# A change to a kernel

A Trainium2 kernel in Tile for eight cores. Each change is traced through the code before it is run; then its result is given, and at the end why.

## The inputs

From the reference program:

~~~python
kernel_name = 'mk_adj_ffn_d1_adj_256_03cdb2'
~~~

The reference program's inputs, by name, type and shape, before any split over the cores:

~~~text
x: bfloat16 [4096, 256]
adj: bfloat16 [4096, 4096]
L0_gnn_W: bfloat16 [256, 256]
L0_gnn_a: bfloat16 [512, 1]
L0_gnn_w_ih: bfloat16 [768, 256]
L0_gnn_w_hh: bfloat16 [768, 256]
L0_gnn_b_ih: bfloat16 [768]
L0_gnn_b_hh: bfloat16 [768]
L0_ffn_gate_w: bfloat16 [256, 16]
L0_ffn_gate_b: bfloat16 [16]
L0_ffn_w1: bfloat16 [16, 256, 512]
L0_ffn_w2: bfloat16 [16, 256, 512]
L0_ffn_w3: bfloat16 [16, 512, 256]
~~~

## The kernel

This version passes the check below. Parts that the changes do not touch are left out, as marked.

~~~python
from contextlib import ExitStack
import concourse.tile as tile
import concourse.bass as bass
from concourse.libnrt import PhysicalAddress, get_dma_mask_from_physical, logical_to_physical_core_id
from concourse import mybir
from concourse import dve_ops
from concourse.masks import make_identity
BF = mybir.dt.bfloat16
F16 = mybir.dt.float16
F32 = mybir.dt.float32
I32 = mybir.dt.int32
U32 = mybir.dt.uint32
ALU = mybir.AluOpType
AF = mybir.ActivationFunctionType
ET = mybir.EngineType
AX = mybir.AxisListType
SH = ("core_a", "core_b", "hbm")
GROUPS = [list(range(8))]
SYNC = mybir.DependencyInfo(mybir.DependencyClass.Sync, mybir.DependencyReason.DATA)
class Plan:
    def __init__(self, start, gap):
        self.ops, self.last_w, self.readers, self.t0, self.gap = [], {}, {}, start, gap
    def add(self, eng, dur, fn, r=(), w=(), at=0.0, bias=0.0):
        i = len(self.ops)
        deps = set()
        for k in r:
            if k in self.last_w:
                deps.add(self.last_w[k])
        for k in w:
            if k in self.last_w:
                deps.add(self.last_w[k])
            deps.update(self.readers.get(k, ()))
        for k in r:
            self.readers.setdefault(k, []).append(i)
        for k in w:
            self.last_w[k] = i
            self.readers[k] = []
        deps.discard(i)
        self.ops.append((eng, dur, fn, sorted(deps), at, bias))
    def issue(self):
        n = len(self.ops)
        rank = [0.0] * n
        for i in range(n - 1, -1, -1):
            eng, dur, fn, deps, at, bias = self.ops[i]
            rank[i] = max(rank[i] + dur, bias)
            for d in deps:
# ... lines 47 to 50 left out
        while left:
            best = None
            for i in left:
                eng, dur, fn, deps, at, bias = self.ops[i]
                if any(done[d] is None for d in deps):
                    continue
                ready = max([self.t0, at] + [done[d] + self.gap for d in deps])
                b = max(ready, free.get(eng, self.t0))
                key = (b, -rank[i], i)
# ... lines 60 to 67 left out
def input_shard_spec():
    return {"x": (SH, None), "adj": (SH, None)}
def kernel(tc, ins, outs):
    nc = tc.nc
    V, A, PE, GP, SP = nc.vector, nc.scalar, nc.tensor, nc.gpsimd, nc.sync
    T4 = range(4)
    def spool(name):
        return tc.sbuf_pool(name=name, bufs=1, reuse_waits="tile")
    chain = []
    def big_dma(out, in_, depth, after=None):
        i = SP.dma_start(out=out, in_=in_)
        if after is not None:
            tc.add_manual_dep(i.ins, after.ins.name, SYNC, reason="behind the exchange")
        if len(chain) >= depth:
            tc.add_manual_dep(i.ins, chain[-depth].ins.name, SYNC, reason="bounded queue")
        chain.append(i)
        return i
    with ExitStack() as top:
        P = top.enter_context(spool("P"))
        psum = top.enter_context(tc.psum_pool(name="ps", bufs=1))
        bk = [psum.tile([128, 512], F32, name="bk%d" % i) for i in range(8)]
        def bb(i):
            return bk[i][:].bitcast(BF)
        xt = P.tile([128, 4, 256], BF, name="xt")
        SP.dma_start(out=xt[:, :, 0:256], in_=ins["x"].rearrange("(t p) d -> p t d", p=128))
        Wt = P.tile([128, 2, 256], BF, name="Wt")
        A.dma_start(out=Wt[:], in_=ins["L0_gnn_W"].rearrange("(k p) f -> p k f", p=128))
        ar = P.tile([4, 128], BF, name="ar")
        SP.dma_start(out=ar[:], in_=ins["L0_gnn_a"].rearrange("(c p) o -> c (p o)", p=128))
        zc = P.tile([128, 1], F32, name="zc")
        V.memset(zc[:], 0.0)
        wrm = P.tile([128, 1], F32, name="wrm")
        A.activation(out=wrm[:], in_=zc[:], func=AF.Exp)
        idb = P.tile([128, 128], BF, name="idb")
        make_identity(nc, idb[:])
        onesb = P.tile([128, 128], BF, name="onesb")
        V.memset(onesb[:], 1.0)
        onesf = P.tile([128, 128], F32, name="onesf")
        V.memset(onesf[:], 1.0)
        mhalf = P.tile([128, 4], F32, name="mhalf")
        V.memset(mhalf[:], -0.5)
        idf = P.tile([128, 128], F32, name="idf")
        V.tensor_copy(idf[:], idb[:])
        tri = P.tile([128, 128], BF, name="tri")
        u16 = P.tile([16, 4, 16], F32, name="u16")
        iota = P.tile([128, 1024], F16, name="iota")
        iot4 = P.tile([128, 4, 16], F32, name="iot4")
        Crz = P.tile([7, 512], BF, name="Crz")
        Cn = P.tile([7, 256], BF, name="Cn")
        Bn = P.tile([2, 256], BF, name="Bn")
        GP.affine_select(out=tri[:], in_=onesb[:], pattern=[[1, 128]], compare_op=ALU.is_gt, fill=0.0, base=0, channel_multiplier=-1)
        GP.affine_select(out=u16[:], in_=onesf[0:16, 0:64].rearrange("p (t e) -> p t e", t=4), pattern=[[0, 4], [1, 16]], compare_op=ALU.is_gt, fill=0.0, base=0, channel_multiplier=-1)
        GP.iota(iota[:], pattern=[[1, 1024]], base=0, channel_multiplier=0, allow_small_or_imprecise_dtypes=True)
        GP.iota(iot4[:], pattern=[[0, 4], [1, 16]], base=0, channel_multiplier=0, allow_small_or_imprecise_dtypes=True)
        e7 = P.tile([128, 7], BF, name="e7")
        V.memset(e7[:], 0.0)
        V.memset(e7[:, 2:5], 1.0)
        selA = P.tile([1, 7], BF, name="selA")
        selB = P.tile([1, 7], BF, name="selB")
        V.memset(selA[:], 0.0)
        V.memset(selA[:, 0:2], 1.0)
        V.memset(selB[:], 0.0)
        V.memset(selB[:, 5:7], 1.0)
        bih = P.tile([1, 768], BF, name="bih")
        bhh = P.tile([1, 768], BF, name="bhh")
        beta = P.tile([7, 1], F32, name="beta")
        V.tensor_scalar(out=beta[:], in0=idf[0:7, 3:4], scalar1=-2.0, scalar2=1.0, op0=ALU.mult, op1=ALU.add)
        xTb = P.tile([128, 2, 512], BF, name="xTb")
        r7 = P.tile([7, 512], BF, name="r7")
        mv = P.tile([128, 4, 2], F32, name="mv")
        std = P.tile([128, 4], F32, name="std")
        rstd = P.tile([128, 4], F32, name="rstd")
        hrs = P.tile([128, 4], F32, name="hrs")
        h32 = P.tile([128, 4, 256], F32, name="h32")
        wcT = P.tile([128, 2, 768], BF, name="wcT")
        whhT = P.tile([128, 2, 768], BF, name="whhT")
        ghn = P.tile([128, 4, 256], F32, name="ghn")
        x1 = P.tile([128, 4, 256], F32, name="x1")
        hp = P.tile([128, 4, 256], BF, name="hp")
        gwf = P.tile([128, 2, 16], F32, name="gwf")
        gbf = P.tile([128, 16], F32, name="gbf")
        cgf = P.tile([128, 16], F32, name="cgf")
        gb = P.tile([128, 16], BF, name="gb")
        gw = P.tile([128, 2, 16], BF, name="gw")
        t8 = P.tile([128, 4, 8], F32, name="t8")
        i8 = P.tile([128, 4, 8], U32, name="i8")
        xnb = P.tile([128, 4, 256], BF, name="xnb")
        NE1 = 9
        wts = {}
        fl = P.tile([1, 2], F32, name="fl")
        fli = P.tile([1, 1], I32, name="fli")
        flo = P.tile([1, 8], F32, name="flo")
        fla = P.tile([1, 8, 8], F32, name="fla")
        def load_expert(pool, e):
            a1 = pool.tile([128, 2, 512], BF, name="w1_%d" % e)
            a2 = pool.tile([128, 2, 512], BF, name="w2_%d" % e)
            a3 = pool.tile([128, 4, 256], BF, name="w3_%d" % e)
            big_dma(a1[:], ins["L0_ffn_w1"][e].rearrange("(k p) h -> p k h", p=128), 4)
            big_dma(a2[:], ins["L0_ffn_w2"][e].rearrange("(k p) h -> p k h", p=128), 4)
            big_dma(a3[:], ins["L0_ffn_w3"][e].rearrange("(k p) o -> p k o", p=128), 4)
            wts[e] = (a1, a2, a3)
        ALLM = {ET.PE, ET.Activation, ET.DVE, ET.Pool, ET.SP}
        with spool("Aa") as S, tc.manual_schedule(engines=ALLM):
            dall = P.tile([32, 512], F32, name="dall")
            xall = P.tile([128, 8, 4, 260], BF, name="xall")
            dl = S.tile([4, 512], F32, name="dl")
            wih = S.tile([128, 6, 256], BF, name="wih")
            whh = S.tile([128, 6, 256], BF, name="whh")
            wihT = S.tile([128, 2, 768], BF, name="wihT")
            adjp = {}
            def load_adj(c, after=None):
                adjp[c] = S.tile([128, 4, 512], BF, name="adjp", tag="adjp", bufs=5)
                return big_dma(adjp[c][:], ins["adj"].rearrange("(t p) j -> p t j", p=128)[:, :, c * 512:(c + 1) * 512], 2, after)
            SP.dma_start(out=bhh[:], in_=ins["L0_gnn_b_hh"].rearrange("(o f) -> o f", o=1))
            SP.dma_start(out=bih[:], in_=ins["L0_gnn_b_ih"].rearrange("(o f) -> o f", o=1))
            big_dma(whh[:], ins["L0_gnn_w_hh"].rearrange("(c p) d -> p c d", p=128), 2)
            coll = tc.collective(replica_groups=GROUPS, shared_outs=[dall[:], xall[:]], sems=3)
# ... lines 185 to 187 left out
            def fill(n, b=7):
                for _ in range(n):
                    PE.matmul(bk[b][:, 0:128], lhsT=onesb[:], rhs=onesb[:], start=True, stop=True)
            for q in range(8):
                PE.matmul(bk[6 + q // 4][:, (q % 4) * 128:(q % 4 + 1) * 128], lhsT=onesb[:], rhs=onesb[:], start=True, stop=True)
            fill(10)
            for k in range(2):
# ... lines 195 to 200 left out
            st = S.tile([128, 4, 6], F32, name="st")
# ... lines 202 to 205 left out
            ve = S.tile([128, 4], F32, name="ve")
            V.tensor_scalar(out=ve[:], in0=mv[:, :, 1], scalar1=1e-5, scalar2=None, op0=ALU.add)
            GP.tensor_tensor(out=rstd[:], in0=ve[:], in1=mhalf[:], op=ALU.pow)
            WT = S.tile([128, 2, 2, 128], BF, name="WT")
            acol = S.tile([128, 4], BF, name="acol")
# ... lines 211 to 219 left out
            M7 = S.tile([128, 4, 7], BF, name="M7")
            nm = S.tile([128, 4, 1], F32, name="nm")
            V.tensor_scalar(out=nm[:], in0=mv[:, :, 0:1], scalar1=-1.0, scalar2=None, op0=ALU.mult)
            V.tensor_copy(M7[:, :, 2:4], nm[:].broadcast_to([128, 4, 2]))
            wax = S.tile([128, 2, 4], BF, name="wax")
            pwv = psm[:, 0:4].rearrange("p (k o) -> p k o", k=2)
            V.tensor_copy(wax[:, :, 0:2], pwv)
            V.tensor_tensor(out=wax[:, :, 2:4], in0=pwv, in1=wax[:, :, 0:2], op=ALU.subtract)
            V.tensor_tensor(out=M7[:, :, 4:5], in0=nm[:], in1=M7[:, :, 2:3], op=ALU.subtract)
            V.tensor_tensor(out=std[:], in0=ve[:], in1=rstd[:], op=ALU.mult)
            stdv = std[:].rearrange("p (t o) -> p t o", o=1)
            V.tensor_copy(M7[:, :, 0:1], stdv)
            V.tensor_tensor(out=M7[:, :, 1:2], in0=stdv, in1=M7[:, :, 0:1], op=ALU.subtract)
            GP.tensor_copy(M7[:, :, 5:7], M7[:, :, 0:2])
            for k in range(2):
                for c in range(6):
                    PE.transpose(bb(4 + k)[:, c * 128:(c + 1) * 128], whh[:, c, k * 128:(k + 1) * 128], idb[:])
            for q, col in enumerate((rstd[:], std[:], nm[:, :, 0])):
                PE.transpose(bk[1][0:4, (q + 1) * 128:(q + 2) * 128], col, idf[:])
            A.activation(out=dl[:, 128:512], in_=bk[1][0:4, 128:512], func=AF.Copy)
            for k in range(2):
                A.activation(out=whhT[:, k, :], in_=bb(4 + k)[:, 0:768], func=AF.Copy)
            q4 = [(kd, h) for kd in range(2) for h in range(2)]
            for (kd, h) in q4:
                PE.matmul(psm[:, 16:18], lhsT=onesb[:], rhs=wax[:, kd, 2 * h:2 * h + 2], start=(kd + h == 0), stop=(kd + h == 2))
            for t in T4:
                for (kd, h) in q4:
                    PE.matmul(psm[:, 32 + t * 2:34 + t * 2], lhsT=xTb[:, kd, t * 128:(t + 1) * 128], rhs=wax[:, kd, 2 * h:2 * h + 2], start=(kd + h == 0), stop=(kd + h == 2))
            mc = S.tile([128, 4, 2], F32, name="mc")
            V.tensor_tensor(out=mc[:], in0=mv[:, :, 0:1].broadcast_to([128, 4, 2]), in1=psm[:, 16:18].rearrange("p (t o) -> p t o", t=1).broadcast_to([128, 4, 2]), op=ALU.mult)
            sd = P.tile([128, 4, 2], F32, name="sd")
            V.tensor_tensor(out=mc[:], in0=psm[:, 32:40].rearrange("p (t o) -> p t o", t=4), in1=mc[:], op=ALU.subtract)
            rstv = rstd[:].rearrange("p (t o) -> p t o", o=1)
            V.tensor_tensor(out=sd[:], in0=mc[:], in1=rstv.broadcast_to([128, 4, 2]), op=ALU.mult)
            crt = {}
            def corr_a(ps_ap, n):
                crt[n] = S.tile([7, n], BF, name="crt%d" % n)
                A.activation(out=crt[n][:], in_=ps_ap, func=AF.Copy, scale=beta[:])
            def corr_v(ps_ap, n, dst):
                V.scalar_tensor_tensor(out=dst, in0=ps_ap, scalar=idf[0:7, 3:4], in1=crt[n][:], op0=ALU.mult, op1=ALU.add)
            PE.transpose(bk[1][0:4, 0:128], sd[:, :, 1], idf[:])
            ready = V.tensor_copy(dl[:, 0:128], bk[1][0:4, 0:128])
            inc = cc.remote_dma_broadcast_einops(dall[:], dl[:], remote_sem=dsem, repeat="R p f -> S (R p) f")
            load_adj(0, after=ready)
            V.tensor_scalar(out=hrs[:], in0=rstd[:], scalar1=0.5, scalar2=None, op0=ALU.mult)
            dgs = S.tile([128, 4, 128], F32, name="dgs")
            for t in T4:
                V.tensor_scalar(out=dgs[:, t, :], in0=idf[:], scalar1=sd[:, t, 0:1], scalar2=None, op0=ALU.mult)
            masks = {}
            turn2 = [0]
            def tbank():
                turn2[0] += 1
                return bb(4 + turn2[0] % 2)
            def mask_t(g):
                c = g // 2
                masks[g] = pt = tbank()
                for jj in range(2):
                    for ti in T4:
                        lo = ((g % 2) * 2 + jj) * 128
                        PE.transpose(pt[:, jj * 512 + ti * 128: jj * 512 + ti * 128 + 128], adjp[c][:, ti, lo:lo + 128], idb[:])
            def mask_e(g):
                mk = S.tile([128, 1024], BF, name="mk%d" % g)
                A.activation(out=mk[:], in_=masks[g], func=AF.Sign)
                masks[g] = mk
            wtb = {}
            def weight_t(src, k):
                wtb[k] = pt = tbank()
                for c in range(6):
                    PE.transpose(pt[:, c * 128:(c + 1) * 128], src[:, c, k * 128:(k + 1) * 128], idb[:])
            def weight_e(dst, k):
                A.activation(out=dst[:, k, :], in_=wtb[k][:, 0:768], func=AF.Copy)
            for t in T4:
                PE.transpose(bb(3)[0:7, 512 + t * 128: 512 + (t + 1) * 128], M7[:, t, :], idb[:])
            held = V.tensor_copy(r7[:], bb(3)[0:7, 512:1024])
            incy = cc.remote_dma_broadcast_einops(xall[:, :, 3, 0:256], xt[:, 3, :], remote_sem=wsem2, repeat="R p d -> S p R d")
            tc.add_manual_dep(cc.last_trigger.ins, held.ins.name, SYNC, reason="behind the scores")
            cc.wait_inc(dsem, inc, acquire=[dall[:]], expected_ns=2500)
            cc.wait_inc(wsem, incx, acquire=[xall[:, :, 0:3]], expected_ns=4000)
            cc.wait_inc(wsem2, incy, acquire=[xall[:, :, 3]], expected_ns=5000)
            coll.__exit__(None, None, None)
            load_adj(1)
            load_adj(2)
            def corr_mm():
                for (bq, lo, n) in ((bk[2], 0, 512), (bk[3], 512, 256)):
                    for k in range(2):
                        PE.matmul(bq[0:7, 0:n], lhsT=e7[:], rhs=whhT[:, k, lo:lo + n], start=(k == 0), stop=False)
                    if n == 512:
                        PE.matmul(bq[0:7, 0:n], lhsT=selA[:], rhs=bih[:, lo:lo + n], start=False, stop=False)
                    PE.matmul(bq[0:7, 0:n], lhsT=selB[:], rhs=bhh[:, lo:lo + n], start=False, stop=True)
            def hidden_n(t):
                tok = slice(t * 128, (t + 1) * 128)
                pg = bk[2 + t // 2][:, (t % 2) * 256:(t % 2) * 256 + 256]
                for k in range(2):
                    PE.matmul(pg, lhsT=xTb[:, k, tok], rhs=whhT[:, k, 512:768], start=(k == 0), stop=False)
                PE.matmul(pg, lhsT=r7[:, tok], rhs=Cn[:], start=False, stop=True)
            def hidden_e(t):
                pg = bk[2 + t // 2][:, (t % 2) * 256:(t % 2) * 256 + 256]
                A.activation(out=ghn[:, t, :], in_=pg, func=AF.Copy, scale=hrs[:, t:t + 1])
            corr_mm()
            PE.matmul(bk[0][:], lhsT=onesf[:], rhs=dgs[:].rearrange("p t i -> p (t i)"), start=True, stop=True)
            corr_a(bk[3][0:7, 0:256], 256)
            corr_v(bk[3][0:7, 0:256], 256, Cn[:])
            corr_a(bk[2][0:7, 0:512], 512)
            mx = S.tile([32, 2], F32, name="mx")
            dg = S.tile([32, 64], F32, name="dg")
            D = P.tile([128, 2], F32, name="D")
            V.tensor_reduce(out=mx[:, 0:1], in_=dall[:, 0:128], axis=AX.X, op=ALU.max)
            V.tensor_scalar(out=dg[:, 0:32], in0=idf[0:32, 0:32], scalar1=mx[:, 0:1], scalar2=None, op0=ALU.mult)
            pmx = bk[1]
            PE.matmul(pmx[:, 0:32], lhsT=onesf[0:32, :], rhs=dg[:, 0:32], start=True, stop=True)
            for q in range(4):
                PE.transpose(pmx[:, 64 + q * 32:96 + q * 32], dall[:, q * 128:(q + 1) * 128], idf[0:32, 0:32])
            V.tensor_reduce(out=D[:, 0:1], in_=pmx[:, 0:32], axis=AX.X, op=ALU.max)
            for t in (2, 3):
                hidden_n(t)
            mask_t(0)
            rl = S.tile([128, 512], F32, name="rl")
            nD = S.tile([128, 1], F32, name="nD")
            V.tensor_scalar(out=nD[:], in0=D[:, 0:1], scalar1=-0.8, scalar2=None, op0=ALU.mult)
            dd = S.tile([128, 32], F32, name="dd")
            V.tensor_scalar(out=dd[:], in0=pmx[:, 64:96], scalar1=D[:, 0:1], scalar2=None, op0=ALU.subtract)
            jc = S.tile([128, 2, 32], F32, name="jc")
            V.tensor_copy(jc[:].rearrange("p a j -> p (a j)"), pmx[:, 128:192])
            Rb = S.tile([128, 512], BF, name="Rb")
            Gj = S.tile([128, 32], F32, name="Gj")
            Aj = S.tile([128, 32], F32, name="Aj")
            A.activation(out=rl[:], in_=bk[0][:], func=AF.Exp, scale=-0.8, bias=nD[:])
            A.activation(out=Gj[:], in_=dd[:], func=AF.Exp, scale=0.2)
            A.activation(out=Aj[:], in_=dd[:], func=AF.Exp)
            mask_e(0)
            for t in (2, 3):
                hidden_e(t)
            V.tensor_scalar(out=Rb[:], in0=rl[:], scalar1=1.0, scalar2=None, op0=ALU.min)
            xcol = xall[:].rearrange("p r t f -> p (r t) f")
            for q in range(2):
                jq = jc[:, q, :].rearrange("p (j o) -> p j o", o=1)
                GP.tensor_copy(xcol[:, :, 256 + 2 * q:257 + 2 * q], jq)
                GP.tensor_tensor(out=xcol[:, :, 257 + 2 * q:258 + 2 * q], in0=jq, in1=xcol[:, :, 256 + 2 * q:257 + 2 * q], op=ALU.subtract)
            V.tensor_tensor(out=Gj[:], in0=Gj[:], in1=pmx[:, 96:128], op=ALU.mult)
            V.tensor_tensor(out=Aj[:], in0=Aj[:], in1=pmx[:, 96:128], op=ALU.mult)
            load_adj(3)
            load_adj(4)
            big_dma(wih[:], ins["L0_gnn_w_ih"].rearrange("(c p) d -> p c d", p=128), 2)
            SP.dma_start(out=Bn[:], in_=ins["L0_gnn_b_ih"].rearrange("(o f) -> (o f)", o=1)[512:768].partition_broadcast(2))
            SP.dma_start(out=gb[:], in_=ins["L0_ffn_gate_b"].rearrange("(o f) -> (o f)", o=1).partition_broadcast(128))
            SP.dma_start(out=gw[:], in_=ins["L0_ffn_gate_w"].rearrange("(k p) e -> p k e", p=128))
            plan = Plan(20.7, 0.15)
            for c in (5, 6, 7):
                plan.add("SP", 0.1, lambda c=c: load_adj(c), r=("adj%d" % (c - 5),), w=("adj%d" % c,))
            Tt = {}
            def ts(g, jj):
                if jj == 0:
                    Tt[g] = S.tile([128, 1024], BF, name="T", tag="T", bufs=5)
                jt = 2 * g + jj
                V.tensor_scalar(out=Tt[g][:, jj * 512:(jj + 1) * 512], in0=Rb[:], scalar1=Gj[:, jt:jt + 1], scalar2=Aj[:, jt:jt + 1], op0=ALU.mult, op1=ALU.max)
            def on_pool(g):
                return g in (2, 5, 8, 11, 14)
            def tt(g):
                (GP if on_pool(g) else V).tensor_tensor(out=masks[g][:], in0=Tt[g][:], in1=masks[g][:], op=ALU.mult)
            acc = [bk[0], bk[1], bk[6], bk[7]]
            prz = [bk[2], bk[3], bk[4], bk[5]]
            seen = [0] * 4
            def attend(g, ti):
                for jj in range(2):
                    jt = 2 * g + jj
                    PE.matmul(acc[ti][:, 0:260], lhsT=masks[g][:, jj * 512 + ti * 128: jj * 512 + (ti + 1) * 128], rhs=xall[:, jt // 4, jt % 4, :], start=(seen[ti] == 0), stop=(seen[ti] == 31))
                    seen[ti] += 1
            def hidden_rz(t):
                tok = slice(t * 128, (t + 1) * 128)
                for k in range(2):
                    PE.matmul(prz[t][:], lhsT=xTb[:, k, tok], rhs=whhT[:, k, 0:512], start=(k == 0), stop=False)
                PE.matmul(prz[t][:], lhsT=r7[:, tok], rhs=Crz[:], start=False, stop=False)
            def fold(kd):
                for kf in range(2):
                    PE.matmul(bk[2][:], lhsT=WT[:, kf, kd, :], rhs=wihT[:, kf, 0:512], start=(kf == 0), stop=(kf == 1))
                for kf in range(2):
                    PE.matmul(bk[3][:, 0:256], lhsT=WT[:, kf, kd, :], rhs=wihT[:, kf, 512:768], start=(kf == 0), stop=(kf == 1))
            def fold_e(kd):
                A.activation(out=wcT[:, kd, 0:512], in_=bk[2][:], func=AF.Copy)
                A.activation(out=wcT[:, kd, 512:768], in_=bk[3][:, 0:256], func=AF.Copy)
            def h_rows(t):
                GP.tensor_scalar(out=h32[:, t, :], in0=xt[:, t, 0:256], scalar1=mv[:, t, 0:1], scalar2=rstd[:, t:t + 1], op0=ALU.subtract, op1=ALU.mult)
            def gate_weights():
                for k in range(2):
                    PE.matmul(bk[3][:, 496:512], lhsT=onesb[:], rhs=gw[:, k, :], start=(k == 0), stop=(k == 1))
            def gate_centre():
                V.tensor_copy(cgf[:], bk[3][:, 496:512])
                V.scalar_tensor_tensor(out=gwf[:], in0=cgf[:].rearrange("p (o e) -> p o e", o=1).broadcast_to([128, 2, 16]), scalar=-1.0 / 256, in1=gw[:], op0=ALU.mult, op1=ALU.add)
            add = plan.add
            tk = [0]
            def bank():
                tk[0] += 1
                return "tb%d" % (tk[0] % 2)
            arrive = {0: 0, 1: 22.9, 2: 24.5, 3: 26.0, 4: 27.5, 5: 30.0, 6: 31.5, 7: 33.0}
            side = []
            def side_jobs(i):
                if i in (2, 3):
                    t = i - 2
                    add("PE", 0.4, lambda: hidden_n(t), w=("b2",))
                    add("ACT", 0.36, lambda: hidden_e(t), r=("b2",), w=("ghn%d" % t,))
                if i in (4, 5, 6, 7):
                    t = i - 4
                    add("Pool", 1.2, lambda: h_rows(t), w=("h%d" % t,), at=38.0 + 2 * t)
                if i in (8, 9):
                    k, key = i - 8, bank()
                    add("PE", 0.42, lambda: weight_t(wih, k), w=(key,), at=31.0)
                    add("ACT", 0.7, lambda: weight_e(wihT, k), r=(key,), w=("wihT%d" % k,))
                if i in (10, 11):
                    kd = i - 10
                    add("PE", 0.8, lambda: fold(kd), r=("wihT0", "wihT1"), w=("b2", "b3"))
                    add("ACT", 0.85, lambda: fold_e(kd), r=("b2", "b3"), w=("wc",))
                if i == 12:
                    add("PE", 0.05, gate_weights, w=("b3",))
                    add("DVE", 0.25, gate_centre, r=("b3",), w=("gwf",))
                    add("Pool", 0.14, lambda: GP.tensor_copy(gbf[:], gb[:]), w=("gbf",), at=38.0)
            def spread():
                V.tensor_reduce(out=mx[:, 1:2], in_=dall[:, 0:128], axis=AX.X, op=ALU.min)
                V.tensor_scalar(out=dg[:, 32:64], in0=idf[0:32, 0:32], scalar1=mx[:, 1:2], scalar2=None, op0=ALU.mult)
            def spread_b():
                PE.matmul(bk[3][:, 448:480], lhsT=onesf[0:32, :], rhs=dg[:, 32:64], start=True, stop=True)
            def spread_c():
                V.tensor_reduce(out=D[:, 1:2], in_=bk[3][:, 448:480], axis=AX.X, op=ALU.min)
                V.tensor_scalar(out=fl[:, 0:1], in0=D[0:1, 1:2], scalar1=D[0:1, 0:1], scalar2=-60.0, op0=ALU.subtract, op1=ALU.is_lt)
            add("DVE", 0.4, spread, w=("sp",), at=41.0)
            add("PE", 0.3, spread_b, r=("sp",), w=("b3",), at=41.0)
            add("DVE", 0.2, spread_c, r=("b3",), w=("fl",), at=41.0)
            add("DVE", 0.65, lambda: corr_v(bk[2][0:7, 0:512], 512, Crz[:]), w=("Crz", "b2"), at=23.5)
            for g in range(16):
                if g >= 1:
                    key = bank()
                    add("PE", 0.54, lambda g=g: mask_t(g), r=("adj%d" % (g // 2),), w=(key,), at=arrive[g // 2])
                    add("ACT", 0.9, lambda g=g: mask_e(g), r=(key,), w=("mk%d" % g,))
                for jj in range(2):
                    add("DVE", 0.33, lambda g=g, jj=jj: ts(g, jj), w=("T%d" % (g % 5),), at=21.3)
                add("Pool" if on_pool(g) else "DVE", 2.07 if on_pool(g) else 0.6, lambda g=g: tt(g), r=("T%d" % (g % 5),), w=("mk%d" % g,))
                for ti in T4:
                    add("PE", 0.27, lambda g=g, ti=ti: attend(g, ti), r=("mk%d" % g, "at%d" % ti), bias=30.0 + 8.0 * (3 - ti))
                side_jobs(g)
            def many(shape, dt, nm):
                return [S.tile(shape, dt, name="%s%d" % (nm, t)) for t in T4]
            rden = S.tile([128, 4], F32, name="rden")
            red = S.tile([128, 4, 2], F32, name="red")
            hpT = many([128, 2, 128], BF, "hpT")
            def quarter(nm):
                w = S.tile([128, 4, 512], BF, name=nm, tag="adjp", bufs=5)[:].rearrange("p a b -> p (a b)").bitcast(F32)
                return w
            wa_, wb_ = quarter("thA"), quarter("thB")
            th = [w[:, i * 512:(i + 1) * 512] for w in (wa_, wb_) for i in range(2)]
            q1, nn, xs = [[w[:, i * 256:(i + 1) * 256] for i in T4] for w in (quarter("q1"), quarter("nn"), quarter("xs"))]
            def gru_sum(t):
                V.tensor_reduce(out=red[:, t, :], in_=acc[t][:, 256:260].rearrange("p (a b) -> p a b", b=2), axis=AX.X, op=ALU.add)
                V.reciprocal(rden[:, t:t + 1], red[:, t, 0:1])
                V.tensor_scalar(out=rden[:, t:t + 1], in0=rden[:, t:t + 1], scalar1=std[:, t:t + 1], scalar2=None, op0=ALU.mult)
                V.tensor_scalar(out=red[:, t, 1:2], in0=red[:, t, 1:2], scalar1=rden[:, t:t + 1], scalar2=None, op0=ALU.mult)
            def gru_hp(t):
                A.activation(out=hp[:, t, :], in_=acc[t][:, 0:256], func=AF.Identity, scale=rden[:, t:t + 1], bias=red[:, t, 1:2])
            def tpv(t):
                return acc[t][:, 264:392].bitcast(BF)
            def gru_t(t):
                for k in range(2):
                    PE.transpose(tpv(t)[:, k * 128:(k + 1) * 128], hp[:, t, k * 128:(k + 1) * 128], idb[:])
            def gru_te(t):
                if t % 2:
                    A.activation(out=hpT[t][:].rearrange("p k i -> p (k i)"), in_=tpv(t), func=AF.Copy)
                else:
                    V.tensor_copy(hpT[t][:].rearrange("p k i -> p (k i)"), tpv(t))
            def gru_a(t):
                for k in range(2):
                    PE.matmul(prz[t][:], lhsT=hpT[t][:, k, :], rhs=wcT[:, k, 0:512], start=False, stop=(k == 1))
            def gru_a2(t):
                PE.matmul(acc[t][:, 0:256], lhsT=r7[0:2, t * 128:(t + 1) * 128], rhs=Bn[:], start=True, stop=False)
                for k in range(2):
                    PE.matmul(acc[t][:, 0:256], lhsT=hpT[t][:, k, :], rhs=wcT[:, k, 512:768], start=False, stop=(k == 1))
            def gru_th(t):
                A.activation(out=th[t], in_=prz[t][:], func=AF.Tanh, scale=hrs[:, t:t + 1])
            def gru_b1(t):
                V.scalar_tensor_tensor(out=q1[t], in0=th[t][:, 0:256], scalar=1.0, in1=ghn[:, t, :], op0=ALU.add, op1=ALU.mult)
            def gru_b2(t):
                V.scalar_tensor_tensor(out=q1[t], in0=acc[t][:, 0:256], scalar=rstd[:, t:t + 1], in1=q1[t], op0=ALU.mult, op1=ALU.add)
            def gru_n(t):
                A.activation(out=nn[t], in_=q1[t], func=AF.Tanh)
            def gru_z1(t):
                V.scalar_tensor_tensor(out=xs[t], in0=th[t][:, 256:512], scalar=1.0, in1=h32[:, t, :], op0=ALU.add, op1=ALU.mult)
            def gru_z2(t):
                V.scalar_tensor_tensor(out=xs[t], in0=xs[t], scalar=0.5, in1=xt[:, t, :], op0=ALU.mult, op1=ALU.add)
            def gru_z3(t):
                GP.tensor_scalar(out=th[t][:, 256:512], in0=th[t][:, 256:512], scalar1=-0.5, scalar2=0.5, op0=ALU.mult, op1=ALU.add)
            def gru_c1(t):
                V.tensor_tensor(out=q1[t], in0=th[t][:, 256:512], in1=nn[t], op=ALU.mult)
            def gru_c2(t):
                V.tensor_tensor(out=x1[:, t, :], in0=q1[t], in1=xs[t], op=ALU.add)
            lg = S.tile([128, 4, 16], F32, name="lg")
            st2 = S.tile([128, 4, 6], F32, name="st2")
            mv2 = S.tile([128, 4, 2], F32, name="mv2")
            nmr = S.tile([128, 4], F32, name="nmr")
            ve2 = S.tile([128, 4], F32, name="ve2")
            rs2 = S.tile([128, 4], F32, name="rs2")
            x1T = [th[t][:, 0:256].rearrange("p (k i) -> p k i", k=2) for t in T4]
            def gate_t(t):
                for k in range(2):
                    PE.transpose(prz[t][:, k * 128:(k + 1) * 128], x1[:, t, k * 128:(k + 1) * 128], idf[:])
            def gate_te(t):
                A.activation(out=th[t][:, 0:256], in_=prz[t][:, 0:256], func=AF.Copy)
            def gate_st(t):
                V.bn_stats(out=st2[:, t, :], in_=x1[:, t, :])
                V.bn_aggr(out=mv2[:, t, :], in_=st2[:, t, :])
                V.tensor_scalar(out=ve2[:, t:t + 1], in0=mv2[:, t, 1:2], scalar1=1e-5, scalar2=None, op0=ALU.add)
            def gate_rs(t):
                GP.tensor_tensor(out=rs2[:, t:t + 1], in0=ve2[:, t:t + 1], in1=mhalf[:, 0:1], op=ALU.pow)
            def gate_mm(t):
                for k in range(2):
                    PE.matmul(prz[t][:, 256:272], lhsT=x1T[t][:, k, :], rhs=gwf[:, k, :], start=(k == 0), stop=(k == 1))
            def gate_pick(t):
                V.scalar_tensor_tensor(out=lg[:, t, :], in0=prz[t][:, 256:272], scalar=rs2[:, t:t + 1], in1=gbf[:], op0=ALU.mult, op1=ALU.add)
                V.max(t8[:, t, :], lg[:, t, :])
                V.max_index(i8[:, t, :], t8[:, t, :], lg[:, t, :])
            def normed_b(t):
                GP.tensor_scalar(out=nmr[:, t:t + 1], in0=mv2[:, t, 0:1], scalar1=rs2[:, t:t + 1], scalar2=-1.0, op0=ALU.mult, op1=ALU.mult)
            def normed(t):
                A.activation(out=xnb[:, t, :], in_=x1[:, t, :], func=AF.Identity, scale=rs2[:, t:t + 1], bias=nmr[:, t:t + 1])
            przk = ["b2", "b3", "tb0", "tb1"]
            for t in T4:
                def K(nm, t=t):
                    return "%s.%d" % (nm, t)
                def op(eng, dur, fn, r="", w="", t=t, K=K):
                    add(eng, dur, lambda: fn(t), r=tuple(K(k) for k in r.split()), w=tuple(K(k) for k in w.split()), bias=34.0 + 8.0 * (3 - t))
                add("PE", 0.81, lambda t=t: hidden_rz(t), r=("Crz",), w=(przk[t], K("prz")), bias=34.0 + 8.0 * (3 - t))
                add("DVE", 0.65, lambda t=t: gru_sum(t), w=("at%d" % t, K("sum")), bias=34.0 + 8.0 * (3 - t))
                op("ACT", 0.45, gru_hp, "sum", "hp")
                op("PE", 0.14, gru_t, "hp", "tp")
                op("DVE" if t % 2 == 0 else "ACT", 0.26, gru_te, "tp", "hpT")
                add("PE", 0.53, lambda t=t: gru_a(t), r=(K("hpT"), "wc"), w=(K("prz"),), bias=34.0 + 8.0 * (3 - t))
                add("PE", 0.4, lambda t=t: gru_a2(t), r=(K("hpT"), "wc"), w=(K("an"), K("hp")), bias=34.0 + 8.0 * (3 - t))
                op("ACT", 0.57, gru_th, "prz", "th thz")
                add("DVE", 0.33, lambda t=t: gru_b1(t), r=(K("th"), "ghn%d" % t), w=(K("q"),), bias=34.0 + 8.0 * (3 - t))
                op("DVE", 0.4, gru_b2, "an", "q")
                op("ACT", 0.31, gru_n, "q", "n")
                add("DVE", 0.33, lambda t=t: gru_z1(t), r=(K("thz"), "h%d" % t), w=(K("xs"),), bias=34.0 + 8.0 * (3 - t))
                op("Pool", 0.37, gru_z3, "", "thz")
                op("DVE", 0.33, gru_z2, "", "xs")
                op("DVE", 0.33, gru_c1, "thz n", "q")
                op("DVE", 0.33, gru_c2, "q xs", "x1")
                op("PE", 0.27, gate_t, "x1", "prz")
                op("ACT", 0.27, gate_te, "prz", "th")
                op("DVE", 0.55, gate_st, "x1", "ve")
                op("Pool", 0.5, gate_rs, "ve", "rs")
                add("PE", 0.25, lambda t=t: gate_mm(t), r=(K("th"), "gwf"), w=(K("prz"),), bias=34.0 + 8.0 * (3 - t))
                add("DVE", 0.4, lambda t=t: gate_pick(t), r=(K("prz"), K("rs"), "gbf"), w=(K("i8"),), bias=34.0 + 8.0 * (3 - t))
                op("Pool", 0.24, normed_b, "rs ve", "nmr")
                op("ACT", 0.49, normed, "rs nmr x1", "xnb")
            def idle():
                for _ in range(3):
                    PE.matmul(bk[0][:, 392:512], lhsT=onesb[:], rhs=onesb[:, 0:120], start=True, stop=True)
            for i in range(22):
                add("PE", 0.3, idle, r=("sum.3",), w=("idle",), at=58.0 + 0.55 * i)
            plan.issue()
            for e in range(NE1):
# ... lines 577 to 580 left out
        e12 = S2.tile([128, 4, 2], F32, name="e12")
        oh1 = S2.tile([128, 4, 16], BF, name="oh1")
        oh2 = S2.tile([128, 4, 16], BF, name="oh2")
        oh = S2.tile([128, 4, 16], BF, name="oh")
        cT = S2.tile([16, 128], F32, name="cT")
        pm = S2.tile([128, 2, 4, 16], F32, name="pm")
        pos = S2.tile([128, 2, 4], F32, name="pos")
        ci = P.tile([1, 32], I32, name="ci")
        xg = S2.tile([128, 2, 1536], BF, name="xg")
        yT = S2.tile([128, 2, 1536], BF, name="yT")
        Gs = S2.tile([128, 8, 512], BF, name="Gs")
        Sd = S2.tile([128, 4, 2, 1024], BF, name="Sd")
        dgg = S2.tile([128, 4, 2, 128], BF, name="dgg")
        gd = S2.tile([128, 4], F32, name="gd")
        gt = S2.tile([128, 4], F32, name="gt")
        g12 = S2.tile([128, 2, 4], F32, name="g12")
        def route(Ss):
# ... lines 598 to 605 left out
            if Ss is not None:
                fill(14)
            PE.matmul(pr[:, 0:64], lhsT=tri[:], rhs=oh[:].rearrange("p t e -> p (t e)"), start=True, stop=False)
            for t in range(1, 4):
                for t2 in range(t):
                    PE.matmul(pr[:, t * 16:(t + 1) * 16], lhsT=onesb[:], rhs=oh[:, t2, :], start=False, stop=False)
            PE.matmul(pr[:, 0:64], lhsT=cT[:], rhs=u16[:].rearrange("p t e -> p (t e)"), start=False, stop=True)
            PE.matmul(po[0:1, 0:16], lhsT=cT[:, 0:1], rhs=idf[0:16, 0:16], start=True, stop=True)
            PE.matmul(po[0:1, 16:32], lhsT=cT[:, 0:1], rhs=u16[:, 0, :], start=True, stop=True)
            if Ss is not None:
                fill(12)
# ... lines 617 to 642 left out
            for c in range(2):
                for d in range(2):
                    if d == 0:
                        A.activation(out=xg[:, d, c * 512:(c + 1) * 512], in_=pxg[c * 2 + d][:], func=AF.Copy)
                    else:
                        V.tensor_copy(xg[:, d, c * 512:(c + 1) * 512], pxg[c * 2 + d][:])
            V.tensor_scalar(out=g12[:, 0, :], in0=gt[:], scalar1=0.5, scalar2=0.5, op0=ALU.mult, op1=ALU.add)
# ... lines 650 to 653 left out
        with tc.sbuf_pool(name="B1", bufs=1, reuse_waits="tile") as S3, tc.manual_schedule(engines={ET.PE}):
            Ss = S3.tile([128, 4, 1024], BF, name="Ss")
# ... lines 656 to 663 left out
        S = top.enter_context(spool("B2"))
        cn, of = [], []
        def load_sizes(q):
            cn.extend(nc.values_load_multi_w_load_instructions(ci[0:1, 4 * q:4 * q + 4], engines=[ET.PE, ET.Activation, ET.DVE], min_val=1, max_val=256, skip_runtime_bounds_check_because="bounded by construction")[1])
            of.extend(nc.values_load_multi_w_load_instructions(ci[0:1, 16 + 4 * q:20 + 4 * q], engines=[ET.Activation, ET.DVE, ET.Pool], min_val=0, max_val=1024, skip_runtime_bounds_check_because="bounded by construction")[1])
            for e in range(4 * q, 4 * q + 4):
                PE.move_shape([PE.shape_register(e), PE.shape_register(16 + e)], [[(1, cn[e]), (1, 1), (1, 1), (1, 1)], [(2, cn[e]), (1, 1), (1, 1), (1, 1)]])
                A.move_shape([A.shape_register(e)], [[(1, cn[e] * 2), (1, 1), (1, 1), (1, 1)]])
                V.move_shape([V.shape_register(e)], [[(1, cn[e] * 2), (1, 1), (1, 1), (1, 1)]])
# ... lines 673 to 675 left out
        def rows_in(e):
            if e % 4 == 0:
                load_sizes(e // 4)
            if e == 0:
                xes[0] = xg[:, :, 0:256]
                return
            xes[e] = S.tile([128, 2, 256], BF, name="xe", tag="xe", bufs=4)
            GP.tensor_copy(xes[e][:], xg[:, :, bass.ds(of[e], 256)])
        def front(u):
            e, hf = units[u]
            sp2, sp = PE.shape_register(16 + e), PE.shape_register(e)
            for wi in range(2):
                for b in range(2):
                    hb = hf * 2 + b
                    for k in range(2):
                        PE.matmul(bk[3 * wi + sets[u]][:, b:512:2].shape_from_register(sp2), lhsT=wts[e][wi][:, k, hb * 128:(hb + 1) * 128], rhs=xes[e][:, k, :].shape_from_register(sp), start=(k == 0), stop=(k == 1))
        def silu(u):
            s1s[u] = S.tile([128, 512], BF, name="s1", tag="s1", bufs=3)
            sa_ = A.shape_register(units[u][0])
            A.activation(out=s1s[u][:].shape_from_register(sa_), in_=bk[sets[u]][:].shape_from_register(sa_), func=AF.Silu)
        def gate(u):
            hids[u] = S.tile([128, 512], BF, name="hid", tag="hid", bufs=4)
            sv = V.shape_register(units[u][0])
            V.custom_op(dve_ops.TENSOR_MUL_SAT, out=hids[u][:].shape_from_register(sv), in0=s1s[u][:].shape_from_register(sv), in1=bk[3 + sets[u]][:].shape_from_register(sv), s0=3.3e38, s1=-3.3e38)
        def back(u):
            e, hf = units[u]
            sp2, sp = PE.shape_register(16 + e), PE.shape_register(e)
            y = bk[6 + e % 2][:].rearrange("p (d n) -> p d n", d=2)
            for b in range(2):
                hb = hf * 2 + b
                for db in range(2):
                    PE.matmul(y[:, db, :].shape_from_register(sp), lhsT=wts[e][2][:, hb, db * 128:(db + 1) * 128], rhs=hids[u][:, b:512:2].shape_from_register(sp2), start=(hb == 0 and db == 0), stop=(hb == 3 and db == 1))
        def rows_out(e):
            y = bk[6 + e % 2][:].rearrange("p (d n) -> p d n", d=2)
            if e % 2:
                V.tensor_copy(yT[:, :, bass.ds(of[e], 256)], y)
            else:
                A.activation(out=yT[:, :, bass.ds(of[e], 256)], in_=y, func=AF.Copy)
        def map_mm(m):
            for t in T4:
                for o in range(2):
                    PE.matmul(bk[maps[m]][:, t * 128:(t + 1) * 128], lhsT=Sd[:, t, o, m * 128:(m + 1) * 128], rhs=dgg[:, t, o, :], start=(o == 0), stop=(o == 1))
        def map_out(m):
            if m % 2 == 0:
                A.activation(out=Gs[:, m, :], in_=bk[maps[m]][:], func=AF.Copy)
            else:
                V.tensor_copy(Gs[:, m, :], bk[maps[m]][:])
        ffn = Plan(0.0, 0.2)
        turn = 0
        for u, (e, hf) in enumerate(units):
            turn += 1
            sets[u] = c = turn % 3
            if hf == 0:
                ffn.add("Pool", 0.55 if e else 0.01, lambda e=e: rows_in(e), w=("xe%d" % (e % 4),))
            ffn.add("PE", 0.28, lambda u=u: front(u), r=("xe%d" % (e % 4),), w=("a%d" % c, "b%d" % c))
            ffn.add("ACT", 0.17, lambda u=u: silu(u), r=("a%d" % c,), w=("s%d" % (u % 3),))
            ffn.add("DVE", 0.17, lambda u=u: gate(u), r=("b%d" % c, "s%d" % (u % 3)), w=("h%d" % (u % 4),))
            ffn.add("PE", 0.14, lambda u=u: back(u), r=("h%d" % (u % 4),), w=("y%d" % (e % 2),))
            if hf == 1:
                if e == 15:
                    ffn.add("ACT", 0.3, lambda: A.activation(out=yT[:, 0, bass.ds(of[15], 256)], in_=bk[7][:, 0:256], func=AF.Copy), r=("y1",))
                    ffn.add("DVE", 0.33, lambda: V.tensor_copy(yT[:, 1, bass.ds(of[15], 256)], bk[7][:, 256:512]), r=("y1",))
                    continue
                ffn.add("DVE" if e % 2 else "ACT", 0.6 if e % 2 else 0.48, lambda e=e: rows_out(e), r=("y%d" % (e % 2),), w=("yT",))
            if u % 4 == 1:
                m = u // 4
                turn += 1
                maps[m] = c = turn % 3
                ffn.add("PE", 0.54, lambda m=m: map_mm(m), w=("a%d" % c,))
                ffn.add("DVE" if m % 2 else "ACT", 0.6 if m % 2 else 0.48, lambda m=m: map_out(m), r=("a%d" % c,), w=("Gs%d" % m,))
        with tc.manual_schedule(engines={ET.PE, ET.Activation, ET.DVE, ET.Pool}):
            ffn.issue()
        ys = S.tile([128, 8, 256], BF, name="ys")
        oall = Sd[:].rearrange("p t o n -> p (t o n)").rearrange("p (t r d) -> p t r d", t=4, r=8)
        outl = [hp[:, t, :] for t in T4]
        def combine_rows():
            for q, b in enumerate((0, 1, 6, 7)):
                for mm in range(2):
                    for db in range(2):
                        PE.transpose(bb(b)[:, mm * 256 + db * 128: mm * 256 + (db + 1) * 128], yT[:, db, (2 * q + mm) * 128:(2 * q + mm + 1) * 128], idb[:])
                dst = ys[:, 2 * q:2 * q + 2, :].rearrange("p m d -> p (m d)")
                if q % 2:
                    V.tensor_copy(dst, bb(b)[:, 0:512])
                else:
                    A.activation(out=dst, in_=bb(b)[:, 0:512], func=AF.Copy)
        def combine_tile(t):
            pot = bk[2 + t]
            for m in range(8):
                PE.matmul(pot[:, 0:256], lhsT=Gs[:, m, t * 128:(t + 1) * 128], rhs=ys[:, m, :], start=(m == 0), stop=(m == 7))
            V.tensor_tensor(out=outl[t], in0=pot[:, 0:256], in1=x1[:, t, :], op=ALU.add)
        def store(t):
            SP.dma_start(out=outs[0].rearrange("(r t p) d -> t p r d", p=128, t=4)[t], in_=oall[:, t])
# ... lines 768 to 783 left out
        def combine_send():
            with tc.collective(replica_groups=GROUPS, shared_outs=[oall], sems=4) as cc:
                for t in T4:
                    combine_tile(t)
                    inc = cc.remote_dma_broadcast_einops(oall[:, t], outl[t], remote_sem=cc.sems[t], repeat="R p d -> S p R d")
                    cc.wait_inc(cc.sems[t], inc, acquire=[oall[:, t]])
            for t in T4:
                store(t)
        V.tensor_reduce(out=fli[:], in_=fla[:].rearrange("p r f -> p (r f)"), axis=AX.X, op=ALU.max)
        combine_rows()
        combine_gather()
        flag = nc.values_load_multi_w_load_instructions(fli[0:1, 0:1], engines=[ET.PE, ET.Activation, ET.DVE, ET.Pool, ET.SP], min_val=0, max_val=1, skip_runtime_bounds_check_because="a comparison")[1][0]
        with tc.If(flag != 0, preferred_fallthrough_block=True, label="rare"):
            sf = Sd[:].rearrange("p t o n -> p (t o n)").bitcast(F32)
            gf = Gs[:].rearrange("p m n -> p (m n)").bitcast(F32)
            top_g = [1536]
            def small(n, parts=128):
                top_g[0] += n
                return gf[0:parts, top_g[0] - n:top_g[0]]
# ... lines 803 to 813 left out
            def rows_of(col, dst):
                for t in T4:
                    V.tensor_scalar(out=dgv[:, t, :], in0=idf[:], scalar1=col[:, t:t + 1], scalar2=None, op0=ALU.mult)
                PE.matmul(bk[2][:], lhsT=onesf[:], rhs=dgs, start=True, stop=True)
                V.tensor_copy(dst, bk[2][:])
            for q in range(2):
# ... lines 820 to 823 left out
            for c in range(8):
                for q in range(4):
                    V.tensor_scalar(out=sel, in0=onesf[0:32, :], scalar1=idf[0:32, 4 * c + q:4 * c + q + 1], scalar2=None, op0=ALU.mult)
                    PE.matmul(bk[3][:, q * 128:(q + 1) * 128], lhsT=sel, rhs=dall[:, 0:128], start=True, stop=True)
                V.tensor_scalar(out=dpl, in0=bk[3][:], scalar1=dm1, scalar2=None, op0=ALU.subtract)
                for t in T4:
# ... lines 830 to 866 left out
            for q in range(4):
                off = nc.values_load_multi_w_load_instructions(ci[0:1, 16 + 4 * q:20 + 4 * q], engines=[ET.Activation, ET.DVE], min_val=0, max_val=1024, skip_runtime_bounds_check_because="bounded by construction")[1]
                for e in range(4 * q, 4 * q + 4):
                    xe = S.tile([128, 2, 256], BF, name="xe", tag="xe", bufs=4)
# ... lines 871 to 892 left out
~~~

## The check

Each version is built for the chip and then run in the instruction-level simulator with its race detector on. The run must end, and the outputs must be finite and agree with the reference within bounds. A version can fail by a data race, a semaphore race, a deadlock, NaN or inf, wrong values, a read of memory that it has not written, or a refusal by the build. The simulator fills memory that was never written with NaN and refuses most reads of bytes that still belong to an earlier tile. Tile gives a tile its slot at its first write; tiles of one tag take their slots in the order in which the code first writes them, while other ready work may be reordered; a deadlock over slots is found when the kernel is built.

## Change 1, to the kernel above

~~~diff
--- before.py
+++ after.py
@@ -297,10 +297,10 @@
             cc.wait_inc(wsem, incx, acquire=[xall[:, :, 0:3]], expected_ns=4000)
             cc.wait_inc(wsem2, incy, acquire=[xall[:, :, 3]], expected_ns=5000)
             coll.__exit__(None, None, None)
-            load_adj(1)
+            load_adj(1, after=held)
             load_adj(2)
-            def corr_mm():
-                for (bq, lo, n) in ((bk[2], 0, 512), (bk[3], 512, 256)):
+            def corr_mm(bq, lo, n):
+                if n:
                     for k in range(2):
                         PE.matmul(bq[0:7, 0:n], lhsT=e7[:], rhs=whhT[:, k, lo:lo + n], start=(k == 0), stop=False)
                     if n == 512:
@@ -315,10 +315,8 @@
             def hidden_e(t):
                 pg = bk[2 + t // 2][:, (t % 2) * 256:(t % 2) * 256 + 256]
                 A.activation(out=ghn[:, t, :], in_=pg, func=AF.Copy, scale=hrs[:, t:t + 1])
-            corr_mm()
+            corr_mm(bk[2], 0, 512)
             PE.matmul(bk[0][:], lhsT=onesf[:], rhs=dgs[:].rearrange("p t i -> p (t i)"), start=True, stop=True)
-            corr_a(bk[3][0:7, 0:256], 256)
-            corr_v(bk[3][0:7, 0:256], 256, Cn[:])
             corr_a(bk[2][0:7, 0:512], 512)
             mx = S.tile([32, 2], F32, name="mx")
             dg = S.tile([32, 64], F32, name="dg")
@@ -330,8 +328,6 @@
             for q in range(4):
                 PE.transpose(pmx[:, 64 + q * 32:96 + q * 32], dall[:, q * 128:(q + 1) * 128], idf[0:32, 0:32])
             V.tensor_reduce(out=D[:, 0:1], in_=pmx[:, 0:32], axis=AX.X, op=ALU.max)
-            for t in (2, 3):
-                hidden_n(t)
             mask_t(0)
             rl = S.tile([128, 512], F32, name="rl")
             nD = S.tile([128, 1], F32, name="nD")
@@ -347,8 +343,6 @@
             A.activation(out=Gj[:], in_=dd[:], func=AF.Exp, scale=0.2)
             A.activation(out=Aj[:], in_=dd[:], func=AF.Exp)
             mask_e(0)
-            for t in (2, 3):
-                hidden_e(t)
             V.tensor_scalar(out=Rb[:], in0=rl[:], scalar1=1.0, scalar2=None, op0=ALU.min)
             xcol = xall[:].rearrange("p r t f -> p (r t) f")
             for q in range(2):
@@ -410,13 +404,17 @@
             def bank():
                 tk[0] += 1
                 return "tb%d" % (tk[0] % 2)
-            arrive = {0: 0, 1: 22.9, 2: 24.5, 3: 26.0, 4: 27.5, 5: 30.0, 6: 31.5, 7: 33.0}
+            arrive = {0: 0, 1: 23.4, 2: 25.0, 3: 26.6, 4: 28.2, 5: 30.5, 6: 32.0, 7: 33.5}
             side = []
             def side_jobs(i):
-                if i in (2, 3):
-                    t = i - 2
-                    add("PE", 0.4, lambda: hidden_n(t), w=("b2",))
-                    add("ACT", 0.36, lambda: hidden_e(t), r=("b2",), w=("ghn%d" % t,))
+                if i == 2:
+                    add("PE", 0.6, lambda: corr_mm(bk[3], 512, 256), w=("b3",), at=27.0)
+                    add("ACT", 0.35, lambda: corr_a(bk[3][0:7, 0:256], 256), r=("b3",), w=("crt256",))
+                    add("DVE", 0.4, lambda: corr_v(bk[3][0:7, 0:256], 256, Cn[:]), r=("crt256",), w=("Cn", "b3"))
+                if i in (3, 4, 5, 6):
+                    t, kb = i - 3, "b2" if i < 5 else "b3"
+                    add("PE", 0.4, lambda: hidden_n(t), r=("Cn",), w=(kb,))
+                    add("ACT", 0.36, lambda: hidden_e(t), r=(kb,), w=("ghn%d" % t,))
                 if i in (4, 5, 6, 7):
                     t = i - 4
                     add("Pool", 1.2, lambda: h_rows(t), w=("h%d" % t,), at=38.0 + 2 * t)
~~~

### Trace

1. The diff, hunk by hunk.
- `load_adj(1, after=held)`: adds a Sync dependency from the DMA of adj chunk 1 to `held`, the DVE copy into `r7`.
- `corr_mm(bq, lo, n)`: the loop over two banks becomes one call per bank; the matmuls are the same.
- The early call is `corr_mm(bk[2], 0, 512)` only; `corr_a`/`corr_v` for n=256 on bk[3] leave the early part.
- `hidden_n(2)`, `hidden_n(3)` (bank 3) and `hidden_e(2)`, `hidden_e(3)` leave the early part.
- `arrive` times move; they are only the `at` hints of the plan.
- `side_jobs`: i=2 adds the bk[3] correction; i=3..6 add hidden_n/hidden_e for t=0..3, with keys b2 (t=0,1) and b3 (t=2,3), reading "Cn".

2. `load_adj(1, after=held)`. `held = V.tensor_copy(r7[:], bb(3)[0:7, 512:1024])` is issued earlier, on DVE. Its data wait is for PE transposes of M7 only. The DMA sits on SP; does `held` wait for anything SP issues later? M7 comes from xt, Wt and ar, all loaded before. No cycle. In `big_dma`, `after` and the chain bound are separate dependencies: chain is whh, adj0, adj1, so adj1 waits on `chain[-2]`, whh. That is satisfiable.

3. Bank 2 in the plan. The early `corr_mm(bk[2], 0, 512)` writes bk[2][0:7, 0:512]; early `corr_a(...,512)` reads it into crt512. In the plan, `corr_v(bk[2][0:7, 0:512], 512, Crz[:])` has w=("Crz","b2") and is added before the g loop. Any later b2 op, hidden_n(0) included, has `last_w["b2"]` = that corr_v, so hidden_n(0) is behind it. Closed by `w=("Crz", "b2"), at=23.5`.

4. Bank 3 in the plan. The order of additions touching b3 is: spread_b (w b3, at=41.0), spread_c (r b3), then i=2: corr_mm (w b3, at=27.0), corr_a (r b3), corr_v (w Cn, b3), i=5,6: hidden_n(2),(3) (w b3), hidden_e (r b3), then fold (i=10,11), gate_weights (i=12).
Question: what does `add` do with spread_b added before corr_mm? The spread ops are added before the g loop, so `last_w["b3"]` = spread_b and readers = [spread_c] when corr_mm is added. Hence corr_mm depends on spread_b and spread_c, both with at=41.0. corr_mm can therefore start no earlier than about 41.7 in the model, whatever `at=27.0` says.

5. Does this only delay, or does it deadlock? corr_mm → corr_a → corr_v (Cn) → hidden_n(0..3) → hidden_e → later. hidden_n(0), needing Cn, writes b2; fold writes b2 and b3, after hidden_n(0..3). fold needs wihT; fold_e writes wc; gru_a needs wc. hidden_rz(0) writes "b2". All edges point from earlier additions to later, since `deps` holds only earlier indices, so the plan is acyclic. Spread ops depend on nothing in the plan but dall and D, mx[:,1:2], which are early. So it is a delay to about 42 us of model time, not a cycle.

6. Is the order right for the data? spread_b writes bk[3][:, 448:480] with start=True; spread_c reads it; then corr_mm writes bk[3][0:7, 0:256] with start=True at k==0, which per the Trainium skill's page on PSUM clears the bits over the bank and the written quadrants but keeps data. spread_c has already read. Closed by key b3.
corr_mm group: `start=(k == 0)`, then k=1, then selB with stop=True. With n=256, the selA matmul is skipped, as before.

7. Late bindings of lambdas. `add("PE", 0.6, lambda: corr_mm(bk[3], 512, 256), ...)` has constants only. `lambda: hidden_n(t)` closes over `t`, local to this call of `side_jobs(i)`. For i=4,5,6, both `if` blocks assign `t`: the first sets `t, kb = i - 3, ...`; the next block, `if i in (4, 5, 6, 7): t = i - 4`, reassigns the same local `t` in the same call. The lambdas run later, in `plan.issue()`, and read the cell's last value. Python closures bind the variable, not the value.
By hand:
- i=3: t=0; no later block for i=3. hidden_n(0), hidden_e(0) run with t=0.
- i=4: t=1, then t=0. The lambdas run hidden_n(0), hidden_e(0), again.
- i=5: t=2, then t=1. The lambdas run hidden_n(1), hidden_e(1), under key b3.
- i=6: t=3, then t=2. The lambdas run hidden_n(2), hidden_e(2), under key b3.
- i=7: only h_rows, t=3.
In the old code the two groups had i in (2,3) and (4..7), disjoint, so no rebinding happened. h_rows lambdas see t=i-4, right.

8. Consequence for ghn. hidden_e writes `ghn[:, t, :]` for t = 0, 0, 1, 2. `ghn[:, 3, :]` is never written: the early hidden_e(3) was removed and the only printed writer is hidden_e. The key strings were formed eagerly, with "ghn%d" for 0,1,2,3, so the plan believes all four are made.

9. Readers. `gru_b1(t)` has `in1=ghn[:, t, :]`, and runs for every t in T4; for t=3 it reads `ghn[:, 3, :]`. ghn is `P.tile([128, 4, 256], F32, name="ghn")`, bufs=1, with its first write in hidden_e(0). Block 3 has 1024 bytes per partition with no writer. Does anything else fill it? Among the printed lines the tile is only named in its declaration, hidden_e and gru_b1; the rare branch is partly left out, but it comes later. So the read meets bytes of an allocated tile never written: NaN fill in the simulator, or bytes of an earlier tile.

10. Which form does the failure take? P is the first pool and its tiles are persistent, so no earlier tile owned those bytes. The check names "a read of memory that it has not written" and says unwritten memory holds NaN. The builder tracks by tile regions; a Tile build refusal for reading a never-written region is not stated. The first meeting is the read itself of never-written memory; NaN showing in the run is its sign.

11. Bank order, with the rebinding. i=5 runs hidden_n(1), bank bk[2], columns 256:512, under b3; i=4's hidden_n(0) and hidden_e(0) are under b2. In the plan these may interleave: hidden_n(1) with start=True may be placed between hidden_n(0) and hidden_e(0). Only bits are cleared and hidden_n is issued whole on PE, so hidden_e(0)'s data survive, and Tile orders real accesses for same-bank engines. Columns differ. Then fold follows both keys. hidden_rz(0) starts bk[2] as an accumulating group, behind fold. No race closes the case earlier.

12. The gate and Cn path: hidden_n(t) needs Cn, written by corr_v; r=("Cn",) orders issue. crt256 is allocated on corr_a. Fine.

13. Weighing. The rebinding of `t` is certain on every schedule: `ghn[:, 3, :]` is read by gru_b1(3) without any writer. The delay of the bank 3 correction behind `at=41.0` is harmless. The forecast is a failure as a read of never-written memory, with NaN as the other name for the same event.

Verdict before the run: it reads memory that it has not written, or goes out of bounds (chance of passing: 3 in 100).

### Result

The version read memory that it had not written, or went out of bounds.

~~~text
concourse.bass_interp.WorkerFailure: Worker process crashed during simulation: 1 (exit code 1), 2 (exit code 1), 3 (exit code 1), 4 (exit code 1), 5 (exit code 1), 6 (exit code 1), 7 (exit code 1), 8 (exit code 1)
Worker 1 raised RuntimeError: Attempt to read data for sbuf tensor ghn_164 (id: 38) accessed memory that's uninitialized
(The other workers' errors are in this exception's `raised`, and on stderr.)
~~~

## Trying a fix

Step 7 found this fault and steps 8 and 9 its read. The refused tensor `ghn_164` is tile `ghn`; its block `t=3` has no writer. A repair must give `hidden_n` and `hidden_e` their own `t`; the other printed plan lambdas are sound.

~~~diff
--- before.py
+++ after.py
@@ -414,6 +414,6 @@
                 if i in (3, 4, 5, 6):
                     t, kb = i - 3, "b2" if i < 5 else "b3"
-                    add("PE", 0.4, lambda: hidden_n(t), r=("Cn",), w=(kb,))
-                    add("ACT", 0.36, lambda: hidden_e(t), r=(kb,), w=("ghn%d" % t,))
+                    add("PE", 0.4, lambda t=t: hidden_n(t), r=("Cn",), w=(kb,))
+                    add("ACT", 0.36, lambda t=t: hidden_e(t), r=(kb,), w=("ghn%d" % t,))
                 if i in (4, 5, 6, 7):
                     t = i - 4
~~~

The defaults fix `t` when each lambda is made, so all four blocks of `ghn` are written, and the keys b2 and b3 again name the banks used. Each is written before its `gru_b1`. No tile, semaphore or operation is added. The remaining risk is a fault behind the first one: the bank 3 work now sits behind `spread_c`, but its edges are acyclic and its groups are issued whole, so a pass is likely. Chance of passing: 92 in 100.

The patched version passed the check.

The run confirms that binding `t` when each lambda is made cures the fault; the patched version was not run on a chip. It adds no order and gives up no part of the change. It shows nothing of `load_adj(1, after=held)` alone. One place could still be mended: `spread_b` and `spread_c`, added earlier on "b3", keep the bank 3 `corr_mm` behind `at=41.0`, so its `at=27.0` has no effect.

## Why change 1 failed

The deciding rule is Python's late binding of closures, seen in the code: a lambda reads the variable when `plan.issue()` runs it, while a key string is formed at once. Before the change the groups `(2, 3)` and `(4, 5, 6, 7)` did not overlap, so no call rebound `t`.

A chip would be harmed (not run): it would use whatever bytes lie in that slice for the fourth block of `x1`.

The trace in hindsight. Steps 7 to 9 decided it. Step 4's "no earlier than about 41.7" holds but is loose: at the earliest `spread` ends at 41.4, `spread_b` runs 41.55 to 41.85 and `spread_c` 42.0 to 42.2, so `corr_mm` is ready at about 42.35 with gap 0.15. That assumes an op finishes its duration after it starts, in lines left out of `issue`. Step 5's "about 42" is nearer, and the verdict did not rest on either.

Step 1's "for t=0..3", step 4's "hidden_n(2),(3)" for i = 5 and 6 and step 5's "hidden_n(0..3)" are the intended reading; step 7 corrects them. In the patched version they hold as written. Step 2 is false in "M7 comes from xt, Wt and ar": the printed lines build `M7` from `mv` and `std` (itself from `ve` and `rstd`), and `Wt` and `ar` do not enter it; there is still no cycle. Step 5 is false in calling `mx[:,1:2]` early: `spread` writes it inside the plan, and `spread_b` and `spread_c` wait for plan entries through "sp" and "b3"; the plan is still acyclic. Step 3 is false for the later b2 operations: only `hidden_n(0)` of i = 3 finds that `corr_v` in `last_w["b2"]`, and the later ones are behind it through the chain of b2 entries. Step 4's list of operations on b3 leaves out `fold_e`, `gate_centre` and `hidden_rz(1)`, all added after `corr_mm`; its conclusion stands. The result settles step 10's doubt: the read is refused at run time, not by the build. Step 10's "NaN showing in the run is its sign" and step 13's "other name" are not what the run showed: the message is a refusal of the read and reports no NaN.

To carry over. When a lambda runs later than it is made, check that no later assignment or loop turn in the same scope rebinds a variable it uses, as when a change makes two blocks of one function serve the same i; then list the values each lambda really sees against the slices that are read.
